# A change to a kernel

A Trainium2 kernel in Tile. Each change is traced through the code before it is run; then its result is given, and at the end why.

## The kernel

This version passes the check below. Parts that the changes do not touch are left out, as marked.

~~~python
import math
from contextlib import ExitStack
import concourse.bass as bass
import concourse.tile as tile
from concourse import mybir
from concourse.masks import make_identity
from concourse._compat import with_exitstack
F32 = mybir.dt.float32
AF = mybir.ActivationFunctionType
ALU = mybir.AluOpType
AX = mybir.AxisListType
P = 128
LN_EPS = 1e-05
DEN_EPS = 1e-06
GATE_MIN = 0.25
def bcast(ap, n):
    shape = list(ap.shape)
    return ap.unsqueeze(len(shape)).to_broadcast(shape + [n])
# ... lines 19 to 42 left out
):
    nc = tc.nc
    B, S, D = query.shape
    E0, _, F = w1.shape
    E1 = W1.shape[0]
    H = wqk.shape[1] // 2
    DH = wv.shape[1] // H
    KD = D // P
    NT = S // P
    NF = F // P
    HB = B // 2
    NG = 4
    GW = D // NG
    HD = 4
    NH1 = D // NG // HD
    RB = S // NH1
    RQ = RB // NG
    const = ctx.enter_context(tc.tile_pool(name="const", bufs=1))
    xpool = ctx.enter_context(tc.tile_pool(name="x", bufs=1))
    wpool = ctx.enter_context(tc.tile_pool(name="w", bufs=5))
    wk = ctx.enter_context(tc.tile_pool(name="wk", bufs=2))
    psum = ctx.enter_context(tc.tile_pool(name="psum", bufs=2, space=bass.MemoryType.PSUM))
    dram = ctx.enter_context(tc.tile_pool(name="dram", bufs=1, space=bass.MemoryType.DRAM))
    def ps_h(name):
        return psum.tile([P, 512], F32, tag="h", name=name, bufs=4)
    def ps_o(name):
        return psum.tile([P, D], F32, tag="o", name=name, bufs=2)
    def ps_m(shape, name):
        return psum.tile(shape, F32, tag="m", name=name, bufs=2)
    x = [xpool.tile([P, NT, D], F32, tag=f"x{b}", name=f"x{b}") for b in range(B)]
    nc.sync.dma_start(x[0], query[0].rearrange("(t p) d -> p t d", p=P))
    ident = const.tile([P, P], F32, name="ident")
    make_identity(nc, ident)
    ones = const.tile([P, P], F32, name="ones")
    nc.gpsimd.memset(ones, 1.0)
    tri = const.tile([P, P], F32, name="tri")
    nc.gpsimd.affine_select(
        out=tri, in_=ones, pattern=[[1, P]], compare_op=ALU.is_ge, fill=0.0,
        base=0, channel_multiplier=-1,
    )
    halfpi = const.tile([P, 1], F32, name="halfpi")
    nc.gpsimd.memset(halfpi, math.pi / 2)
    desc = const.tile([P, E1], F32, name="desc")
    for e in range(E1):
        nc.gpsimd.memset(desc[:, e : e + 1], float(E1 - e))
    low = const.tile([P, E1, E1], F32, name="low")
    nc.gpsimd.memset(low, 1.0)
    nc.gpsimd.affine_select(
        out=low, in_=low, pattern=[[1, E1], [-1, E1]], compare_op=ALU.is_ge, fill=0.0,
# ... lines 92 to 104 stand in the diff
    nc.sync.dma_start(Wr_sb, Wr.rearrange("(k p) e -> p k e", p=P))
    rb_sb = const.tile([P, E0], F32, name="rb_sb")
    nc.sync.dma_start(rb_sb, router_b.partition_broadcast(P))
    br_sb = const.tile([P, E1], F32, name="br_sb")
    nc.sync.dma_start(br_sb, br.partition_broadcast(P))
    modT, mrows = [], []
    with tc.tile_pool(name="mod", bufs=2) as mp:
        for l, (c, wmod) in enumerate(((c0, wmod0), (c1, wmod1))):
            cT = mp.tile([P, KD, B], F32, tag="cT", name=f"cT{l}")
            nc.sync.dma_start(cT, c.rearrange("(k p) b -> p k b", p=P))
            wm = mp.tile([P, KD, 6 * D], F32, tag="wm", name=f"wm{l}")
            nc.sync.dma_start(wm, wmod.rearrange("(k p) n -> p k n", p=P))
            sc = mp.tile([P, KD, B], F32, tag="sc", name=f"sc{l}")
            nc.scalar.activation(sc, cT, AF.Silu)
            rows = mp.tile([B, 6, D], F32, tag="rows", name=f"rows{l}")
# ... lines 120 to 147 left out
    def mod_rows(l, j, n, b, name):
        g = wk.tile([P, n, D], F32, tag=f"rows{n}", name=f"{name}{l}_{b}", bufs=2)
        nc.sync.dma_start(g, mrows[l][b, j : j + n, :].partition_broadcast(P))
        return g
    def stats(b, nm):
        st = wk.tile([P, NT, 6], F32, tag="st", name=f"st{nm}")
        mv = wk.tile([P, NT, 2], F32, tag="mv", name=f"mv{nm}")
        for t in range(NT):
            nc.vector.bn_stats(st[:, t, :], x[b][:, t, :])
            nc.vector.bn_aggr(mv[:, t, :], st[:, t, :])
        v = wk.tile([P, NT], F32, tag="var", name=f"var{nm}")
        nc.vector.tensor_scalar(v, mv[:, :, 1], LN_EPS, None, ALU.add)
        r = wk.tile([P, NT], F32, tag="rstd", name=f"rstd{nm}")
        nc.scalar.activation(r, v, AF.Sqrt)
        nc.vector.reciprocal(r, r)
        n = wk.tile([P, NT], F32, tag="newton", name=f"newton{nm}")
        nc.vector.scalar_tensor_tensor(n, r, -0.5, r, ALU.mult, ALU.mult)
        nc.vector.tensor_mul(n, n, v)
        nc.vector.scalar_tensor_tensor(r, n, 1.5, r, ALU.add, ALU.mult)
        return mv, r
    def norm_T(l, b, dst):
        mv, r = stats(b, f"{l}_{b}")
        xn = wk.tile([P, NT, D], F32, tag="xn", name=f"xn{l}_{b}", bufs=1)
        for t in range(NT):
            nc.vector.tensor_scalar(
                xn[:, t, :], x[b][:, t, :], mv[:, t, 0:1], r[:, t : t + 1],
                ALU.subtract, ALU.mult,
            )
        for k in range(KD):
            pt = ps_m([P, NT, P], f"pt{l}_{b}_{k}")
            for t in range(NT):
                nc.tensor.transpose(pt[:, t, :], xn[:, t, k * P : (k + 1) * P], ident)
            flat = pt.rearrange("p t q -> p (t q)")
            if len(dst.shape) == 4:
                flat = flat.rearrange("p (h r) -> p h r", h=dst.shape[2])
            nc.scalar.activation(
                dst[:, k], flat, AF.Identity,
                bias=modT[l][:, 0, k, b : b + 1], scale=modT[l][:, 1, k, b : b + 1],
            )
    def residual(po, gate, b, t, name):
# ... lines 188 to 306 stand in the diff
        nc.vector.tensor_mul(o, o, desc[:, :E].unsqueeze(1).to_broadcast([P, NT, E]))
        k = wk.tile([P, NT], F32, tag="rm", name=f"k{name}", bufs=4)
        nc.vector.tensor_reduce(k, o, AX.X, ALU.max)
        nc.vector.tensor_tensor(o, o, bcast(k, E), ALU.is_equal)
    class Moe:
        def __init__(self, l, batches, slots):
            self.l, self.batches = l, batches
# ... lines 314 to 404 stand in the diff
            upto = wk.tile([P, E, E], F32, tag="upto", name=f"upto{nm}", bufs=1)
            nc.vector.tensor_tensor(
                upto, low[:, :E, :E], nt.unsqueeze(1).to_broadcast([P, E, E]), ALU.mult
            )
            end = wk.tile([P, E], F32, tag="end", name=f"end{nm}")
# ... lines 410 to 457 stand in the diff
            ):
                wt = wpool.tile([P, KD * F], F32, tag="w", name=f"w{nm}_{n}")
                m = KD if kind == "k" else NF
                view = wt.rearrange("p (m f) -> p m f", m=m)
                nc.sync.dma_start(
# ... lines 463 to 470 stand in the diff
            pt = ps_m([P, KD, P], f"pxs{nm}")
            for k in range(KD):
# ... lines 473 to 478 stand in the diff
                pp = []
                for n in range(len(ws) - 1):
                    p1 = ps_h(f"p{n}_{nm}_{q}")
                    for f4 in range(4):
                        f = 4 * q + f4
                        for k in range(KD):
                            nc.tensor.matmul(
                                p1[:, f4 * P : (f4 + 1) * P], ws[n][:, k, f * P : (f + 1) * P], xT[:, k, :],
                                start=(k == 0), stop=(k == KD - 1),
                            )
                    pp.append(p1)
                nc.scalar.activation(gq, pp[0], AF.Silu if l == 0 else AF.Gelu)
                if l == 0:
                    nc.vector.tensor_mul(gq, gq, pp[1])
            po = ps_o(f"po{nm}")
# ... lines 494 to 534 stand in the diff
        for i in range(NG):
            raw = ap1.tile([P, NG, 2, GH, HD], F32, tag="s", name=f"wqraw{k}_{i}", bufs=2)
            nc.sync.dma_start(
                raw.rearrange("p w a g d -> p (w a g d)"),
                wqkvw[k * P : (k + 1) * P, i * NG * GW : (i + 1) * NG * GW],
            )
            for a in range(2):
                for d in range(HD):
# ... lines 543 to 548 stand in the diff
            norm_T(1, half * HB + i, hT[:, :, :, i, :])
            yield
        for i in range(NG):
            o = ap1.tile([P, NH1, GW], F32, tag="o", name=f"o{half}_{i}", bufs=1)
            for gh in range(2):
                nm = f"{half}_{i}_{gh}"
                q = ap1.tile([P, HD, NG, GH, NH1], F32, tag="q", name=f"q{nm}")
                qf = q.rearrange("p d w g h -> p (d w g) h")
                for hb in range(NH1 // 4):
                    pq = ps_m([P, 4, HD * NG * GH], f"pqk{nm}_{hb}")
                    for hh in range(4):
                        h = hb * 4 + hh
                        for k in range(KD):
                            nc.tensor.matmul(
                                pq[:, hh],
# ... lines 564 to 571 left out
                full = [P, GC, NH1, NH1]
                for gc in range(GH // GC):
# ... lines 574 to 576 left out
                    def part(w, d, rows):
                        v = q[:, d, w, gs, :]
                        return bcast(v, NH1) if rows else v.unsqueeze(2).to_broadcast(full)
                    far = [
                        ap1.tile(full, F32, tag="far", name=f"far{nm2}_{d}") for d in range(2)
# ... lines 582 to 606 left out
                    nc.vector.tensor_reduce(m, s, AX.X, ALU.add)
                    nc.vector.reciprocal(m, m)
                    yield
                    for d in (1, 2, 3, 0):
                        pv = far
                        if d:
                            pv = ap1.tile(full, F32, tag="pr", name=f"pv{nm2}_{d}", bufs=1)
                            nc.vector.tensor_tensor(pv, s, part(2, d, False), ALU.mult)
                            yield
                        nc.vector.tensor_reduce(ov[:, :, d, :], pv, AX.X, ALU.add)
                        yield
                    o4 = oc.rearrange("p h (g d) -> p h g d", d=HD)
                    nc.vector.tensor_tensor(o4, o4, bcast(m.rearrange("p g h -> p h g"), HD), ALU.mult)
                    nc.vector.tensor_tensor(
# ... lines 621 to 627 stand in the diff
                    nc.tensor.transpose(pt[:, hh, :], o[:, hb * 4 + hh, :], ident)
                pv = pt.rearrange("c h (b r u) -> c u b h r", b=HB, u=NG)
                for u in range(NG):
                    nc.scalar.copy(
                        owT[(u % 2) * GW : (u % 2 + 1) * GW, u // 2, :, hb * 4 : hb * 4 + 4, :],
# ... lines 633 to 673 stand in the diff
    import concourse.tile as _tile
    from concourse import mybir as _mybir
    from concourse.bass_utils import run_bass_kernel_spmd as _run
    a = {k: _np.asarray(v) for k, v in inputs.items()}
    H, D, DH = a["L0_attn_W_V"].shape
    ins = {
        "query": a["L0_attn_query"],
        "wqk": _np.concatenate([a["L0_attn_W_Q"][:, :, 0].T, a["L0_attn_W_K"][:, :, 0].T], axis=1),
        "wv": a["L0_attn_W_V"].transpose(1, 0, 2).reshape(D, H * DH),
        "wo": a["L0_attn_W_O"].transpose(2, 1, 0).reshape(H * DH, D),
# ... lines 684 to 701 left out
    for name, v in ins.items():
        v = _np.ascontiguousarray(v)
        arrays[f"in_{name}_dram"] = v
        args.append(
            nc.dram_tensor(f"in_{name}_dram", v.shape, _mybir.dt.from_np(v.dtype), kind="ExternalInput").ap()
        )
    shape = a["L0_attn_query"].shape
    args.append(nc.dram_tensor("out_0_dram", shape, F32, kind="ExternalOutput").ap())
# ... lines 710 to 713 left out
~~~

## The check

Each version is built for the chip and then run in the instruction-level simulator with its race detector on. The run must end, and the outputs must be finite and agree with the reference within bounds. A version can fail by a data race, a semaphore race, a deadlock, NaN or inf, wrong values, a read of memory that it has not written, or a refusal by the build. The simulator fills memory that was never written with NaN and refuses most reads of bytes that still belong to an earlier tile. Tile gives a tile its slot at its first write; tiles of one tag take their slots in the order in which the code first writes them, while other ready work may be reordered; a deadlock over slots is found when the kernel is built. The race detector takes semaphore waits and drains, with what follows from them, as order. Queue order serves between TensorE's matmuls and transposes, except in the row-tile case below; on another engine it does not order a compute instruction's write after an earlier compute instruction's read, whatever the distance. It also counts as data races, when nothing orders them, two engines on one PSUM bank and 32-partition quadrant, reads included; two matmuls from different row tiles of one tiling mode into one bank and quadrant; and two Pool instructions in which different Q7 cores both read or both write the same 16 partitions, the cores being counted from each operand's start partition. A wait on an engine's compute instruction covers its earlier compute instructions. Most reads of SBUF or PSUM bytes last written under another tensor's name are refused, padding included.

## Change 1, to the kernel above

~~~diff
--- before.py
+++ after.py
@@ -92,13 +92,25 @@
         base=0, channel_multiplier=0,
     )
     TH = HB * NT
+    CAP = B * NT // 2
     JMAX = 2 * TH + E0 - 1
-    iota_i = const.tile([P, JMAX], mybir.dt.int32, name="iota_i")
-    nc.gpsimd.iota(iota_i, pattern=[[1, JMAX]], base=0, channel_multiplier=0)
-    iota = const.tile([P, JMAX], F32, name="iota")
-    nc.vector.tensor_copy(iota, iota_i)
+    I32 = mybir.dt.int32
+    int_i = const.tile([P, JMAX], I32, name="int_i")
+    def counts(name, step, part):
+        nc.gpsimd.iota(int_i, pattern=[[step, JMAX]], base=0, channel_multiplier=part)
+        f = const.tile([P, JMAX], F32, name=name)
+        nc.vector.tensor_copy(f, int_i)
+        return f
+    iota = counts("iota", 1, 0)
+    slot = counts("slot", P, 1)
     thr = const.tile([P, TH], F32, name="thr")
     nc.vector.tensor_scalar(thr, iota[:, :TH], float(P), None, ALU.mult)
+    DUMP = 2 * TH * P
+    spare = const.tile([P, 2, JMAX], F32, name="spare")
+    nc.vector.tensor_scalar(spare[:, 0], slot, float(DUMP), None, ALU.add)
+    nc.vector.tensor_scalar(spare[:, 1], spare[:, 0], -1.0, None, ALU.mult)
+    cbase = const.tile([P, E1], F32, name="cbase")
+    nc.vector.tensor_scalar(cbase, iota[:, :E1], float(CAP * P), -1.0, ALU.mult, ALU.add)
     rw_sb = const.tile([P, KD, E0], F32, name="rw_sb")
     nc.sync.dma_start(rw_sb, router_w.rearrange("(k p) e -> p k e", p=P))
     Wr_sb = const.tile([P, KD, E1], F32, name="Wr_sb")
@@ -188,119 +200,131 @@
         tmp = wk.tile([P, D], F32, tag="tmp", name=name, bufs=2)
         nc.vector.tensor_mul(tmp, po, gate)
         nc.gpsimd.tensor_tensor(x[b][:, t, :], x[b][:, t, :], tmp, ALU.add)
+    W = D + 2
     slots = []
     for i in range(2):
-        hs = dram.tile([JMAX * P, D], F32, name=f"hs{i}")
-        ys = dram.tile([JMAX * P, D], F32, name=f"ys{i}")
-        init = [
-            nc.sync.dma_start(
-                hs.rearrange("(j p) d -> p j d", p=P)[:, :, k * P : (k + 1) * P],
-                ones.unsqueeze(1).to_broadcast([P, JMAX, P]),
-            ).ins
-            for k in range(KD)
-        ]
-        slots.append({"hs": hs, "ys": ys, "before": init})
-    with tc.tile_pool(name="at0", bufs=2) as ap:
-        wqk_sb = ap.tile([P, KD, 2 * H], F32, tag="wqk", name="wqk_sb", bufs=1)
-        nc.sync.dma_start(wqk_sb, wqk.rearrange("(k p) n -> p k n", p=P))
-        wv_sb = ap.tile([P, KD, H * DH], F32, tag="wv", name="wv_sb", bufs=1)
-        nc.sync.dma_start(wv_sb, wv.rearrange("(k p) n -> p k n", p=P))
-        NJ = H * DH // P
-        wo_sb = ap.tile([P, NJ, D], F32, tag="wo", name="wo_sb", bufs=1)
-        nc.sync.dma_start(wo_sb, wo.rearrange("(j p) d -> p j d", p=P))
-        for b in range(1, B):
-            nc.sync.dma_start(x[b], query[b].rearrange("(t p) d -> p t d", p=P))
-        HG = 512 // DH
-        for b in range(B):
-            hT = ap.tile([P, KD, S], F32, tag="hT0", name=f"hT0_{b}")
-            norm_T(0, b, hT)
-            ga = mod_rows(0, 2, 1, b, "ga")[:, 0]
-            pq = ps_m([P, NT, 2 * H], f"pq{b}")
-            for t in range(NT):
+        hs = dram.tile([(E1 * CAP + E1) * P, W], F32, name=f"hs{i}")
+        slots.append({"hs": hs, "before": []})
+    def clear_slots():
+        fill = fp.tile([P, W], F32, tag="xs", name="fill", bufs=3)
+        nc.gpsimd.memset(fill, 1.0)
+        for sl in slots:
+            rows = sl["hs"].rearrange("(p j) d -> p j d", p=P)
+            n = rows.shape[1] // 4
+            for k in range(4):
+                sl["before"].append(
+                    nc.scalar.dma_start(
+                        rows[:, k * n : (k + 1) * n], fill.unsqueeze(1).to_broadcast([P, n, W])
+                    ).ins
+                )
+    fp = ctx.enter_context(tc.tile_pool(name="ffn", bufs=2))
+    at0 = ExitStack()
+    ap = at0.enter_context(tc.tile_pool(name="at0", bufs=2))
+    wqk_sb = ap.tile([P, KD, 2 * H], F32, tag="wqk", name="wqk_sb", bufs=1)
+    nc.sync.dma_start(wqk_sb, wqk.rearrange("(k p) n -> p k n", p=P))
+    wv_sb = ap.tile([P, KD, H * DH], F32, tag="wv", name="wv_sb", bufs=1)
+    nc.sync.dma_start(wv_sb, wv.rearrange("(k p) n -> p k n", p=P))
+    NJ = H * DH // P
+    wo_sb = ap.tile([P, NJ, D], F32, tag="wo", name="wo_sb", bufs=1)
+    nc.sync.dma_start(wo_sb, wo.rearrange("(j p) d -> p j d", p=P))
+    for b in range(1, B):
+        nc.sync.dma_start(x[b], query[b].rearrange("(t p) d -> p t d", p=P))
+    clear_slots()
+    HG = 512 // DH
+    def attend0(b):
+        hT = ap.tile([P, KD, S], F32, tag="hT0", name=f"hT0_{b}")
+        norm_T(0, b, hT)
+        ga = mod_rows(0, 2, 1, b, "ga")[:, 0]
+        pq = ps_m([P, NT, 2 * H], f"pq{b}")
+        for t in range(NT):
+            for k in range(KD):
+                nc.tensor.matmul(
+                    pq[:, t, :], hT[:, k, t * P : (t + 1) * P], wqk_sb[:, k, :],
+                    start=(k == 0), stop=(k == KD - 1),
+                )
+        th = ap.tile([P, NT, 2 * H], F32, tag="th", name=f"th{b}")
+        nc.scalar.activation(th, pq, AF.Tanh)
+        cs = ap.tile([P, NT, 2, 2 * H], F32, tag="cs", name=f"cs{b}")
+        nc.scalar.activation(cs[:, :, 0, :], th, AF.Sin, bias=halfpi, scale=math.pi / 4)
+        nc.scalar.activation(cs[:, :, 1, :], th, AF.Sin, scale=math.pi / 4)
+        before = ap.tile([P, NT - 1, 2, H], F32, tag="before", name=f"before{b}")
+        nc.gpsimd.tensor_copy(before[:, 0], cs[:, 0, :, H:])
+        for t in range(1, NT - 1):
+            nc.gpsimd.tensor_tensor(before[:, t], before[:, t - 1], cs[:, t, :, H:], ALU.add)
+        pd = ps_m([P, NT, 2, H], f"pd{b}")
+        nc.tensor.matmul(pd, tri, cs[:, :, :, H:], start=True, stop=False)
+        nc.tensor.matmul(pd[:, 1:], ones, before, start=False, stop=True)
+        ab = ap.tile([P, NT, 2, H], F32, tag="ab", name=f"ab{b}")
+        rd = ap.tile([P, NT, H], F32, tag="rd", name=f"rd{b}")
+        for i in range(2):
+            nc.vector.tensor_mul(ab[:, :, i, :], cs[:, :, i, :H], pd[:, :, i, :])
+        nc.vector.tensor_add(rd, ab[:, :, 0, :], ab[:, :, 1, :])
+        nc.vector.tensor_scalar(rd, rd, DEN_EPS, None, ALU.add)
+        nc.vector.reciprocal(rd, rd)
+        for i in range(2):
+            nc.vector.tensor_mul(ab[:, :, i, :], cs[:, :, i, :H], rd)
+        yield
+        carry = {}
+        for t in range(NT):
+            hdT = ap.tile([P, NJ, P], F32, tag="hdT", name=f"hdT{b}_{t}")
+            for g in range(H // HG):
+                pv = ps_h(f"pv{b}_{t}_{g}")
                 for k in range(KD):
                     nc.tensor.matmul(
-                        pq[:, t, :], hT[:, k, t * P : (t + 1) * P], wqk_sb[:, k, :],
+                        pv, hT[:, k, t * P : (t + 1) * P], wv_sb[:, k, g * 512 : (g + 1) * 512],
                         start=(k == 0), stop=(k == KD - 1),
                     )
-            th = ap.tile([P, NT, 2 * H], F32, tag="th", name=f"th{b}")
-            nc.scalar.activation(th, pq, AF.Tanh)
-            cs = ap.tile([P, NT, 2, 2 * H], F32, tag="cs", name=f"cs{b}")
-            nc.scalar.activation(cs[:, :, 0, :], th, AF.Sin, bias=halfpi, scale=math.pi / 4)
-            nc.scalar.activation(cs[:, :, 1, :], th, AF.Sin, scale=math.pi / 4)
-            pd = ps_m([P, NT, 2, H], f"pd{b}")
-            for t in range(NT):
-                for u in range(t + 1):
+                kv = ap.tile([P, 2, HG, DH], F32, tag="kv", name=f"kv{b}_{t}_{g}", bufs=4)
+                for i in range(2):
+                    nc.vector.tensor_mul(
+                        kv[:, i],
+                        pv.rearrange("p (h e) -> p h e", h=HG),
+                        bcast(cs[:, t, i, H + g * HG : H + (g + 1) * HG], DH),
+                    )
+                hd = []
+                for i in range(2):
+                    pc = ps_h(f"pc{b}_{t}_{g}_{i}")
+                    if t > 0:
+                        nc.tensor.matmul(
+                            pc, ones, carry[g][:, i].rearrange("p h e -> p (h e)"),
+                            start=True, stop=False,
+                        )
                     nc.tensor.matmul(
-                        pd[:, t], tri if u == t else ones, cs[:, u, :, H:],
-                        start=(u == 0), stop=(u == t),
-                    )
-            ab = ap.tile([P, NT, 2, H], F32, tag="ab", name=f"ab{b}")
-            rd = ap.tile([P, NT, H], F32, tag="rd", name=f"rd{b}")
-            for i in range(2):
-                nc.vector.tensor_mul(ab[:, :, i, :], cs[:, :, i, :H], pd[:, :, i, :])
-            nc.vector.tensor_add(rd, ab[:, :, 0, :], ab[:, :, 1, :])
-            nc.vector.tensor_scalar(rd, rd, DEN_EPS, None, ALU.add)
-            nc.vector.reciprocal(rd, rd)
-            for i in range(2):
-                nc.vector.tensor_mul(ab[:, :, i, :], cs[:, :, i, :H], rd)
-            carry = {}
-            for t in range(NT):
-                hdT = ap.tile([P, NJ, P], F32, tag="hdT", name=f"hdT{b}_{t}")
-                for g in range(H // HG):
-                    pv = ps_h(f"pv{b}_{t}_{g}")
-                    for k in range(KD):
-                        nc.tensor.matmul(
-                            pv, hT[:, k, t * P : (t + 1) * P], wv_sb[:, k, g * 512 : (g + 1) * 512],
-                            start=(k == 0), stop=(k == KD - 1),
-                        )
-                    kv = ap.tile([P, 2, HG, DH], F32, tag="kv", name=f"kv{b}_{t}_{g}", bufs=5)
-                    for i in range(2):
-                        nc.vector.tensor_mul(
-                            kv[:, i],
-                            pv.rearrange("p (h e) -> p h e", h=HG),
-                            bcast(cs[:, t, i, H + g * HG : H + (g + 1) * HG], DH),
-                        )
-                    hd = []
-                    for i in range(2):
-                        pc = ps_h(f"pc{b}_{t}_{g}_{i}")
-                        if t > 0:
-                            nc.tensor.matmul(
-                                pc, ones, carry[g][:, i].rearrange("p h e -> p (h e)"),
-                                start=True, stop=False,
-                            )
-                        nc.tensor.matmul(
-                            pc, tri, kv[:, i].rearrange("p h e -> p (h e)"),
-                            start=(t == 0), stop=True,
-                        )
-                        hi = ap.tile([P, HG, DH], F32, tag=f"hd{i}", name=f"hd{b}_{t}_{g}_{i}")
-                        nc.vector.tensor_mul(
-                            hi,
-                            pc.rearrange("p (h e) -> p h e", h=HG),
-                            bcast(ab[:, t, i, g * HG : (g + 1) * HG], DH),
-                        )
-                        hd.append(hi)
-                    if t == 0:
-                        carry[g] = kv
-                    elif t < NT - 1:
-                        sums = ap.tile([P, 2, HG, DH], F32, tag="sums", name=f"sums{b}_{t}_{g}", bufs=4)
-                        nc.gpsimd.tensor_tensor(sums, carry[g], kv, ALU.add)
-                        carry[g] = sums
-                    nc.vector.tensor_add(hd[0], hd[0], hd[1])
-                    heads = hd[0].rearrange("p h e -> p (h e)")
-                    pt = ps_m([P, 4, P], f"pht{b}_{t}_{g}")
-                    for j in range(4):
-                        nc.tensor.transpose(pt[:, j, :], heads[:, j * P : (j + 1) * P], ident)
-                    nc.scalar.copy(hdT[:, 4 * g : 4 * g + 4, :], pt)
-                po = ps_o(f"poa{b}_{t}")
-                for j in range(NJ):
-                    nc.tensor.matmul(
-                        po, hdT[:, j, :], wo_sb[:, j, :], start=(j == 0), stop=(j == NJ - 1),
-                    )
-                residual(po, ga, b, t, f"ra{b}_{t}")
-    fp = ctx.enter_context(tc.tile_pool(name="ffn", bufs=2))
+                        pc, tri, kv[:, i].rearrange("p h e -> p (h e)"),
+                        start=(t == 0), stop=True,
+                    )
+                    hi = ap.tile([P, HG, DH], F32, tag=f"hd{i}", name=f"hd{b}_{t}_{g}_{i}")
+                    nc.vector.tensor_mul(
+                        hi,
+                        pc.rearrange("p (h e) -> p h e", h=HG),
+                        bcast(ab[:, t, i, g * HG : (g + 1) * HG], DH),
+                    )
+                    hd.append(hi)
+                if t == 0:
+                    carry[g] = kv
+                elif t < NT - 1:
+                    sums = carry[g]
+                    if t == 1:
+                        sums = ap.tile([P, 2, HG, DH], F32, tag="sums", name=f"sums{b}_{g}", bufs=2)
+                    nc.gpsimd.tensor_tensor(sums, carry[g], kv, ALU.add)
+                    carry[g] = sums
+                nc.vector.tensor_add(hd[0], hd[0], hd[1])
+                heads = hd[0].rearrange("p h e -> p (h e)")
+                pt = ps_m([P, 4, P], f"pht{b}_{t}_{g}")
+                for j in range(4):
+                    nc.tensor.transpose(pt[:, j, :], heads[:, j * P : (j + 1) * P], ident)
+                nc.scalar.copy(hdT[:, 4 * g : 4 * g + 4, :], pt)
+                if g == 0:
+                    yield
+            po = ps_o(f"poa{b}_{t}")
+            for j in range(NJ):
+                nc.tensor.matmul(
+                    po, hdT[:, j, :], wo_sb[:, j, :], start=(j == 0), stop=(j == NJ - 1),
+                )
+            residual(po, ga, b, t, f"ra{b}_{t}")
+            yield
     SYNC = mybir.DependencyInfo(mybir.DependencyClass.Sync, mybir.DependencyReason.DATA)
     SPE = mybir.EngineType.SP
-    PAD = TH // 2
     def first_max(v, E, m, o, name):
         nc.vector.tensor_reduce(m, v, AX.X, ALU.max)
         nc.vector.tensor_tensor(o, v, bcast(m, E), ALU.is_equal)
@@ -314,91 +338,134 @@
             self.nm = nm = f"{l}_{batches[0]}"
             self.E = E0 if l == 0 else E1
             self.C = 2 if l == 0 else 1
-            self.J = self.C * TH + self.E - 1
+            self.TH = len(batches) * NT
+            self.J = self.C * self.TH + self.E - 1
             self.slots = slots
-            self.hs, self.ys = slots["hs"], slots["ys"]
-        def route(self):
+            self.hs = slots["hs"]
+            self.before = slots["before"]
+            slots["before"] = self.loads = []
+            self.ys = dram.tile([DUMP + self.J * P, D], F32, name=f"ys{nm}")
+            self.scattered, self.results = [], []
+            self.run_ = None
+        def route(self, i):
             l, E, C, nm = self.l, self.E, self.C, self.nm
             r_sb, b_sb = (rw_sb, rb_sb) if l == 0 else (Wr_sb, br_sb)
-            ht = fp.tile([P, TH, D], F32, tag="ht", name=f"ht{nm}", bufs=1)
-            acc = [
-                fp.tile([P, PAD + TH, E], F32, tag=f"acc{i}", name=f"acc{i}_{nm}", bufs=1)
-                for i in range(3)
+            b = self.batches[i]
+            bm = f"{l}_{b}"
+            ht = [
+                fp.tile([P, NT, W], F32, tag=f"ht{c}", name=f"ht{c}_{bm}", bufs=2 - c) for c in range(C)
             ]
-            for a in acc:
-                nc.gpsimd.memset(a[:, :PAD, :], 0.0)
-            ch = [fp.tile([P, TH, E], F32, tag=f"ch{i}", name=f"ch{i}_{nm}", bufs=1) for i in range(C)]
-            self.gp = [fp.tile([P, TH], F32, tag=f"gp{i}", name=f"gp{i}_{nm}", bufs=2) for i in range(C)]
-            for i, b in enumerate(self.batches):
-                bm = f"{l}_{b}"
-                ts_ = slice(i * NT, (i + 1) * NT)
-                ss = mod_rows(l, 3, 2, b, "ss")
-                mv, r = stats(b, f"f{bm}")
+            h0 = ht[0]
+            ss = mod_rows(l, 3, 2, b, "ss")
+            mv, r = stats(b, f"f{bm}")
+            for t in range(NT):
+                h = h0[:, t, :D]
+                nc.vector.scalar_tensor_tensor(
+                    h, x[b][:, t, :], mv[:, t, 0:1], ss[:, 1], ALU.subtract, ALU.mult
+                )
+                nc.vector.scalar_tensor_tensor(h, h, r[:, t : t + 1], ss[:, 0], ALU.mult, ALU.add)
+            if C == 2:
+                nc.gpsimd.tensor_copy(ht[1][:, :, :D], h0[:, :, :D])
+            for c in range(C):
                 for t in range(NT):
-                    h = ht[:, i * NT + t, :]
-                    nc.vector.scalar_tensor_tensor(
-                        h, x[b][:, t, :], mv[:, t, 0:1], ss[:, 1], ALU.subtract, ALU.mult
-                    )
-                    nc.vector.scalar_tensor_tensor(h, h, r[:, t : t + 1], ss[:, 0], ALU.mult, ALU.add)
-                yield
-                hT = wk.tile([P, KD, S], F32, tag="xn", name=f"hTr{bm}", bufs=1)
+                    tt = i * NT + t
+                    nc.gpsimd.tensor_scalar(
+                        ht[c][:, t, D : D + 1], slot[:, tt : tt + 1], float(c * TH * P), None, ALU.add
+                    )
+            yield
+            hT = wk.tile([P, KD, S], F32, tag="xn", name=f"hTr{bm}", bufs=1)
+            for k in range(KD):
+                pt = ps_m([P, NT, P], f"ptr{bm}_{k}")
+                for t in range(NT):
+                    nc.tensor.transpose(pt[:, t, :], h0[:, t, k * P : (k + 1) * P], ident)
+                nc.scalar.copy(hT[:, k], pt.rearrange("p t q -> p (t q)"))
+            pl = ps_m([P, NT, E], f"pl{bm}")
+            for t in range(NT):
                 for k in range(KD):
-                    pt = ps_m([P, NT, P], f"ptr{bm}_{k}")
-                    for t in range(NT):
-                        nc.tensor.transpose(pt[:, t, :], ht[:, i * NT + t, k * P : (k + 1) * P], ident)
-                    nc.scalar.copy(hT[:, k], pt.rearrange("p t q -> p (t q)"))
-                pl = ps_m([P, NT, E], f"pl{bm}")
-                for t in range(NT):
-                    for k in range(KD):
-                        nc.tensor.matmul(
-                            pl[:, t, :], hT[:, k, t * P : (t + 1) * P], r_sb[:, k, :],
-                            start=(k == 0), stop=(k == KD - 1),
-                        )
-                yield
-                z = wk.tile([P, NT, E], F32, tag="z", name=f"z{bm}")
-                nc.vector.tensor_tensor(z, pl, b_sb.unsqueeze(1).to_broadcast([P, NT, E]), ALU.add)
-                now = acc[0][:, PAD + i * NT : PAD + (i + 1) * NT, :]
-                m = [g[:, ts_] for g in self.gp]
-                o = [c_[:, ts_, :] for c_ in ch]
-                if l == 0:
-                    s = wk.tile([P, NT], F32, tag="rs", name=f"s{b}")
-                    nc.vector.tensor_reduce(s, z, AX.X, ALU.max)
-                    nc.vector.tensor_tensor(z, z, bcast(s, E), ALU.subtract)
-                    nc.scalar.activation(z, z, AF.Exp)
-                    nc.vector.tensor_reduce(s, z, AX.X, ALU.add)
-                    nc.vector.reciprocal(s, s)
-                    nc.vector.tensor_mul(z, z, bcast(s, E))
-                    first_max(z, E, m[0], o[0], f"a{b}")
-                    nc.vector.scalar_tensor_tensor(z, o[0], -2.0, z, ALU.mult, ALU.add)
-                    first_max(z, E, m[1], o[1], f"b{b}")
-                    nc.vector.tensor_add(now, o[0], o[1])
-                    nc.vector.tensor_add(s, m[0], m[1])
-                    nc.vector.reciprocal(s, s)
-                    for q in m:
-                        nc.vector.tensor_mul(q, q, s)
-                else:
-                    nc.scalar.activation(z, z, AF.Exp, scale=-1.0)
-                    nc.vector.tensor_scalar(z, z, 1.0, None, ALU.add)
-                    nc.vector.reciprocal(z, z)
-                    first_max(z, E, m[0], o[0], f"c{b}")
-                    nc.vector.tensor_copy(now, o[0])
-                yield
-            src, dst, other = acc
-            for n in range(TH.bit_length() - 1):
-                sh = 1 << n
-                nc.vector.tensor_add(
-                    dst[:, PAD:, :], src[:, PAD:, :], src[:, PAD - sh : PAD - sh + TH, :]
-                )
-                src, dst, other = (dst, other, src) if n == 0 else (dst, src, other)
-            pre = src[:, PAD - 1 : PAD - 1 + TH, :]
-            pk = ps_m([P, TH, E], f"pk{nm}")
-            nc.tensor.matmul(pk, tri, acc[0][:, PAD:, :], start=True, stop=False)
-            nc.tensor.matmul(pk, ones, pre, start=False, stop=True)
+                    nc.tensor.matmul(
+                        pl[:, t, :], hT[:, k, t * P : (t + 1) * P], r_sb[:, k, :],
+                        start=(k == 0), stop=(k == KD - 1),
+                    )
+            yield
+            z = wk.tile([P, NT, E], F32, tag="z", name=f"z{bm}")
+            nc.vector.tensor_tensor(z, pl, b_sb.unsqueeze(1).to_broadcast([P, NT, E]), ALU.add)
+            m = [
+                wk.tile([P, NT], F32, tag=f"top{c}", name=f"top{c}_{bm}", bufs=2) for c in range(C)
+            ]
+            ch = [
+                wk.tile([P, NT, E], F32, tag=f"ch{c}", name=f"ch{c}_{bm}", bufs=2) for c in range(C)
+            ]
+            if l == 0:
+                s = wk.tile([P, NT], F32, tag="rs", name=f"s{b}")
+                nc.vector.tensor_reduce(s, z, AX.X, ALU.max)
+                nc.vector.tensor_tensor(z, z, bcast(s, E), ALU.subtract)
+                nc.scalar.activation(z, z, AF.Exp)
+                nc.vector.tensor_reduce(s, z, AX.X, ALU.add)
+                nc.vector.reciprocal(s, s)
+                nc.vector.tensor_mul(z, z, bcast(s, E))
+                first_max(z, E, m[0], ch[0], f"a{b}")
+                nc.vector.scalar_tensor_tensor(z, ch[0], -2.0, z, ALU.mult, ALU.add)
+                first_max(z, E, m[1], ch[1], f"b{b}")
+                now = wk.tile([P, NT, E], F32, tag="now", name=f"now{bm}", bufs=2)
+                nc.vector.tensor_add(now, ch[0], ch[1])
+                nc.vector.tensor_add(s, m[0], m[1])
+                nc.vector.reciprocal(s, s)
+                for c in range(C):
+                    nc.vector.tensor_mul(ht[c][:, :, D + 1], m[c], s)
+            else:
+                nc.scalar.activation(z, z, AF.Exp, scale=-1.0)
+                nc.vector.tensor_scalar(z, z, 1.0, None, ALU.add)
+                nc.vector.reciprocal(z, z)
+                first_max(z, E, m[0], ch[0], f"c{b}")
+                now = ch[0]
+                nc.vector.tensor_copy(ht[0][:, :, D + 1], m[0])
+            pre = fp.tile([P, NT + 1, E], F32, tag=f"pre{E}", name=f"pre{bm}", bufs=3)
+            if i == 0:
+                nc.vector.memset(pre[:, 0], 0.0)
+            else:
+                nc.vector.tensor_copy(pre[:, 0], self.run_)
+            for t in range(NT):
+                nc.vector.tensor_add(pre[:, t + 1], pre[:, t], now[:, t])
+            self.run_ = pre[:, NT]
+            pk = ps_m([P, NT, E], f"pk{bm}")
+            nc.tensor.matmul(pk, tri, now, start=True, stop=False)
+            nc.tensor.matmul(pk, ones, pre[:, :NT], start=False, stop=True)
+            yield
+            rank = wk.tile([P, NT, E], F32, tag="rank", name=f"rank{bm}", bufs=2)
+            nc.vector.tensor_tensor(
+                rank, pk, cbase[:, :E].unsqueeze(1).to_broadcast([P, NT, E]), ALU.add
+            )
+            at = wk.tile([P, NT, E], F32, tag="at", name=f"at{bm}", bufs=2)
+            pos = []
+            for c in range(C):
+                nc.vector.tensor_mul(at, ch[c], rank)
+                p_ = fp.tile([P, NT], I32, tag=f"pos{c}", name=f"pos{c}_{bm}", bufs=3)
+                with nc.allow_low_precision("whole numbers"):
+                    nc.vector.tensor_reduce(p_, at, AX.X, ALU.add)
+                pos.append(p_)
+            for t in range(NT):
+                for c in range(C):
+                    ins = nc.gpsimd.indirect_dma_start(
+                        out=self.hs,
+                        out_offset=bass.IndirectOffsetOnAxis(ap=pos[c][:, t : t + 1], axis=0),
+                        in_=ht[c][:, t, :],
+                        in_offset=None,
+                    ).ins
+                    for d in self.before:
+                        tc.add_manual_dep(ins, d.name, SYNC, reason="slots are free")
+                    tc.declare_no_dep(ins, group=f"sc{nm}", reason="each row has its own slot")
+                    tc.add_to_no_dep_group(f"sc{nm}", ins)
+                    self.scattered.append(ins)
+            yield
+        def table(self):
+            E, J, nm = self.E, self.J, self.nm
             pn = ps_m([P, E], f"pn{nm}")
-            nc.tensor.matmul(pn, ones, src[:, PAD + TH - 1, :], start=True, stop=True)
+            nc.tensor.matmul(pn, ones, self.run_, start=True, stop=True)
+            n = wk.tile([P, E], F32, tag="cnt", name=f"cnt{nm}", bufs=1)
+            nc.vector.tensor_copy(n, pn)
             cmp_ = wk.tile([P, E, TH], F32, tag="cmp", name=f"cmp{nm}", bufs=1)
             nc.vector.tensor_tensor(
-                cmp_, bcast(pn, TH), thr.unsqueeze(1).to_broadcast([P, E, TH]), ALU.is_gt
+                cmp_, bcast(n, TH), thr.unsqueeze(1).to_broadcast([P, E, TH]), ALU.is_gt
             )
             nt = wk.tile([P, E], F32, tag="nt", name=f"nt{nm}")
             nc.vector.tensor_reduce(nt, cmp_, AX.X, ALU.add)
@@ -410,48 +477,39 @@
             nc.vector.tensor_reduce(end, upto, AX.X, ALU.add)
             base = wk.tile([P, E], F32, tag="base", name=f"base{nm}")
             nc.vector.tensor_sub(base, end, nt)
-            nc.vector.tensor_scalar(base, base, float(P), -1.0, ALU.mult, ALU.add)
-            rank = fp.tile([P, TH, E], F32, tag="rank", name=f"rank{nm}", bufs=1)
-            nc.vector.tensor_tensor(rank, pk, base.unsqueeze(1).to_broadcast([P, TH, E]), ALU.add)
-            self.pos = []
-            for i in range(C):
-                nc.vector.tensor_mul(ch[i], ch[i], rank)
-                p_ = fp.tile([P, TH], mybir.dt.int32, tag=f"pos{i}", name=f"pos{i}_{nm}", bufs=2)
-                with nc.allow_low_precision("whole numbers"):
-                    nc.vector.tensor_reduce(p_, ch[i], AX.X, ALU.add)
-                self.pos.append(p_)
-            J = self.J
-            past = wk.tile([1, J, E], F32, tag="past", name=f"past{nm}", bufs=1)
-            nc.vector.tensor_tensor(
-                past, bcast(iota[0:1, :J], E), end[0:1].unsqueeze(1).to_broadcast([1, J, E]), ALU.is_ge
-            )
-            which = wk.tile([1, J], F32, tag="which", name=f"which{nm}", bufs=1)
-            nc.vector.tensor_reduce(which, past, AX.X, ALU.add)
-            self.which = fp.tile([1, J], mybir.dt.int32, tag="whichi", name=f"whichi{nm}", bufs=2)
-            nc.vector.tensor_scalar(self.which, which, float(E - 1), None, ALU.min)
-            yield
-            self.scattered, self.loads = [], []
-            for t in range(TH):
-                for i in range(C):
-                    ins = nc.gpsimd.indirect_dma_start(
-                        out=self.hs,
-                        out_offset=bass.IndirectOffsetOnAxis(ap=self.pos[i][:, t : t + 1], axis=0),
-                        in_=ht[:, t, :],
-                        in_offset=None,
-                    ).ins
-                    for s in self.slots["before"]:
-                        tc.add_manual_dep(ins, s.name, SYNC, reason="slots are free")
-                    tc.declare_no_dep(ins, group=f"sc{nm}", reason="each row has its own slot")
-                    tc.add_to_no_dep_group(f"sc{nm}", ins)
-                    self.scattered.append(ins)
-                if t % 4 == 3:
-                    yield
+            full = [P, J, E]
+            def of_tile(v, op, rows, dst, name, weigh=None):
+                t_ = wk.tile(full, F32, tag="past", name=f"{name}{nm}", bufs=1)
+                nc.vector.tensor_tensor(
+                    t_, bcast(rows[:, :J], E), v.unsqueeze(1).to_broadcast(full), op
+                )
+                if weigh is not None:
+                    nc.vector.tensor_tensor(t_, t_, weigh.unsqueeze(1).to_broadcast(full), ALU.mult)
+                nc.vector.tensor_reduce(dst, t_, AX.X, ALU.add)
+            which = wk.tile([P, J], F32, tag="which", name=f"which{nm}", bufs=1)
+            of_tile(end, ALU.is_ge, iota, which, "past")
+            self.tab = fp.tile([P, 2, J], I32, tag=f"tab{E}", name=f"tab{nm}", bufs=2)
+            nc.vector.tensor_scalar(self.tab[:, 0], which, float(E - 1), None, ALU.min)
+            nc.vector.tensor_scalar(nt, nt, -1.0, float(CAP), ALU.mult, ALU.add)
+            skip = wk.tile([P, J], F32, tag="skip", name=f"skip{nm}", bufs=1)
+            of_tile(end, ALU.is_ge, iota, skip, "rows", weigh=nt)
+            nc.vector.tensor_add(skip, skip, iota[:, :J])
+            nc.vector.tensor_scalar(self.tab[:, 1], skip, float(P), None, ALU.mult)
+            lim = wk.tile([P, E], F32, tag="lim", name=f"lim{nm}", bufs=1)
+            nc.vector.scalar_tensor_tensor(lim, base, float(P), n, ALU.mult, ALU.add)
+            self.used = fp.tile([P, J], F32, tag=f"used{E}", name=f"used{nm}", bufs=2)
+            of_tile(lim, ALU.is_lt, slot, self.used, "lim")
+            of_tile(base, ALU.is_lt, iota, skip, "bef")
+            nc.vector.tensor_sub(self.used, self.used, skip)
         def tile(self, j):
             l, nm = self.l, f"{self.nm}_{j}"
-            e = nc.values_load(
-                self.which[0:1, j : j + 1], engines=[SPE], min_val=0, max_val=self.E - 1,
-                skip_runtime_bounds_check_because="a count of at most E, cut to E - 1",
-            )
+            e, row = [
+                nc.values_load(
+                    self.tab[0:1, i, j : j + 1], engines=[SPE], min_val=0, max_val=top,
+                    skip_runtime_bounds_check_because="a count of at most E, and its rows",
+                )
+                for i, top in enumerate((self.E - 1, (self.E * CAP + self.E - 1) * P))
+            ]
             ws = []
             for n, (src, kind) in enumerate(
                 ((w1, "k"), (w3, "k"), (w2, "f")) if l == 0 else ((W1, "k"), (W2, "f"))
@@ -463,8 +521,8 @@
                     view, src[bass.ds(e, 1)].rearrange("o (m p) f -> p (o m) f", p=P)
                 )
                 ws.append(view)
-            xs = fp.tile([P, D], F32, tag="xs", name=f"xs{nm}", bufs=2)
-            ld = nc.sync.dma_start(xs, self.hs[j * P : (j + 1) * P, :]).ins
+            xs = fp.tile([P, W], F32, tag="xs", name=f"xs{nm}", bufs=3)
+            ld = nc.sync.dma_start(xs, self.hs[bass.ds(row, P), :]).ins
             self.loads.append(ld)
             for s in self.scattered:
                 tc.add_manual_dep(ld, s.name, SYNC, reason="rows of the slots")
@@ -473,6 +531,12 @@
                 nc.tensor.transpose(pt[:, k, :], xs[:, k * P : (k + 1) * P], ident)
             xT = fp.tile([P, KD, P], F32, tag="xT", name=f"xT{nm}", bufs=2)
             nc.scalar.copy(xT, pt)
+            place = fp.tile([P, 1], F32, tag="place", name=f"place{nm}", bufs=4)
+            nc.vector.scalar_tensor_tensor(
+                place, xs[:, D : D + 1], spare[:, 1, j : j + 1], self.used[:, j : j + 1], ALU.add, ALU.mult
+            )
+            to = fp.tile([P, 1], I32, tag="to", name=f"to{nm}", bufs=4)
+            nc.vector.tensor_tensor(to, place, spare[:, 0, j : j + 1], ALU.add)
             g = fp.tile([P, NF, P], F32, tag="g", name=f"g{nm}", bufs=2)
             for q in range(NF // 4):
                 gq = g[:, 4 * q : 4 * q + 4, :].rearrange("p f t -> p (f t)")
@@ -494,41 +558,67 @@
             for f in range(NF):
                 nc.tensor.matmul(po, g[:, f, :], ws[-1][:, f, :], start=(f == 0), stop=(f == NF - 1))
             y = fp.tile([P, D], F32, tag="y", name=f"y{nm}", bufs=2)
-            nc.scalar.copy(y, po)
-            nc.sync.dma_start(self.ys[j * P : (j + 1) * P, :], y)
-        def combine(self):
-            l = self.l
-            for i, b in enumerate(self.batches):
-                gb = mod_rows(l, 5, 1, b, "gb")[:, 0]
-                for t in range(NT):
-                    tt = i * NT + t
-                    for c in range(self.C):
-                        yg = fp.tile([P, D], F32, tag="yg", name=f"yg{l}_{b}_{t}_{c}", bufs=2)
-                        nc.gpsimd.indirect_dma_start(
-                            out=yg,
-                            out_offset=None,
-                            in_=self.ys,
-                            in_offset=bass.IndirectOffsetOnAxis(ap=self.pos[c][:, tt : tt + 1], axis=0),
-                        )
-                        nc.vector.scalar_tensor_tensor(
-                            yg, yg, self.gp[c][:, tt : tt + 1], gb, ALU.mult, ALU.mult
-                        )
-                        nc.gpsimd.tensor_tensor(x[b][:, t, :], x[b][:, t, :], yg, ALU.add)
-                if l == 1:
-                    nc.sync.dma_start(out[b].rearrange("(t p) d -> p t d", p=P), x[b])
-        def run(self, steps, n):
+            nc.scalar.mul(y, po, xs[:, D + 1 : D + 2])
+            ins = nc.gpsimd.indirect_dma_start(
+                out=self.ys,
+                out_offset=bass.IndirectOffsetOnAxis(ap=to, axis=0),
+                in_=y,
+                in_offset=None,
+            ).ins
+            tc.declare_no_dep(ins, group=f"ys{self.nm}", reason="each result has its own row")
+            tc.add_to_no_dep_group(f"ys{self.nm}", ins)
+            self.results.append(ins)
+        def combine(self, i):
+            l, C, b = self.l, self.C, self.batches[i]
+            gb = mod_rows(l, 5, 1, b, "gb")[:, 0]
+            TP = NT // C
+            for u in range(C):
+                yl = fp.tile([P, C, TP, D], F32, tag="yl", name=f"yl{l}_{b}_{u}", bufs=2)
+                for c in range(C):
+                    r0 = c * TH * P + i * S + u * TP * P
+                    ld = nc.sync.dma_start(
+                        yl[:, c], self.ys[r0 : r0 + TP * P, :].rearrange("(t p) d -> p t d", p=P)
+                    ).ins
+                    for s in self.results:
+                        tc.add_manual_dep(ld, s.name, SYNC, reason="results of all tiles")
+                if C == 2:
+                    nc.vector.tensor_add(yl[:, 0], yl[:, 0], yl[:, 1])
+                nc.vector.tensor_mul(
+                    yl[:, 0], yl[:, 0], gb.unsqueeze(1).to_broadcast([P, TP, D])
+                )
+                xb = x[b][:, u * TP : (u + 1) * TP, :]
+                nc.vector.tensor_add(xb, xb, yl[:, 0])
+            if l == 1:
+                nc.sync.dma_start(out[b].rearrange("(t p) d -> p t d", p=P), x[b])
+        def run(self, steps, n, first=0):
             for j in range(self.J):
                 self.tile(j)
-                for _ in range(n):
-                    next(steps, None)
+                if j >= first:
+                    for _ in range(n):
+                        next(steps, None)
             for _ in steps:
                 pass
-            self.slots["before"] = self.loads
     first, second = list(range(HB)), list(range(HB, B))
     even, odd = list(range(0, B, 2)), list(range(1, B, 2))
     GH = NH1 // 2
     GC = 4
     CW = GH * HD
+    def chain(*parts):
+        for p in parts:
+            yield from p
+    def drain(steps):
+        for _ in steps:
+            pass
+    m0, m1 = Moe(0, first, slots[0]), Moe(0, second, slots[1])
+    for b in first:
+        drain(attend0(b))
+        drain(m0.route(b))
+    a1 = chain(*(chain(attend0(b), m1.route(b - HB)) for b in second))
+    for _ in range(5):
+        next(a1)
+    m0.table()
+    m0.run(a1, 2)
+    at0.close()
     ap1 = ctx.enter_context(tc.tile_pool(name="at1", bufs=2))
     wq_sb = ap1.tile([P, KD, NG, 2, HD, NG, GH], F32, tag="wq", name="wq_sb", bufs=1)
     for k in range(KD):
@@ -543,6 +633,17 @@
                     nc.gpsimd.tensor_copy(wq_sb[:, k, i, a, d], raw[:, :, a, :, d])
     wout_sb = ap1.tile([P, KD, D], F32, tag="wout", name="wout_sb", bufs=1)
     nc.sync.dma_start(wout_sb, wout.rearrange("(k p) d -> p k d", p=P))
+    def attend_out(half, i, owT):
+        b = 2 * i + half
+        ga = mod_rows(1, 2, 1, b, "ga")[:, 0]
+        for t in range(HB):
+            po = ps_o(f"pao{b}_{t}")
+            for k in range(KD):
+                nc.tensor.matmul(
+                    po, owT[:, k, t].rearrange("p h r -> p (h r)"), wout_sb[:, k, :],
+                    start=(k == 0), stop=(k == KD - 1),
+                )
+            residual(po, ga, b, t, f"rao{b}_{t}")
     def attend(half, owTs):
         hT = ap1.tile([P, KD, NH1, HB, RB], F32, tag="hTa", name=f"hTa{half}", bufs=1)
         for i in range(HB):
@@ -621,7 +722,7 @@
                         o4, o4, q[:, :, 3, gs, :].rearrange("p d g h -> p h g d"), ALU.mult
                     )
                     yield
-            owT = ap1.tile([P, KD, HB, NH1, RQ], F32, tag="owT", name=f"owT{half}_{i}", bufs=4)
+            owT = ap1.tile([P, KD, HB, NH1, RQ], F32, tag="owT", name=f"owT{half}_{i}", bufs=3)
             for hb in range(NH1 // 4):
                 pt = ps_m([GW, 4, P], f"pot{half}_{i}_{hb}")
                 for hh in range(4):
@@ -633,41 +734,35 @@
                         pv[:, u],
                     )
                 yield
-            owTs.append(owT)
-    def attend_out(half, owTs):
-        for i in range(NG):
-            b = 2 * i + half
-            ga = mod_rows(1, 2, 1, b, "ga")[:, 0]
-            for t in range(HB):
-                po = ps_o(f"pao{b}_{t}")
-                for k in range(KD):
-                    nc.tensor.matmul(
-                        po, owTs[i][:, k, t].rearrange("p h r -> p (h r)"), wout_sb[:, k, :],
-                        start=(k == 0), stop=(k == KD - 1),
-                    )
-                residual(po, ga, b, t, f"rao{b}_{t}")
-    m0, m1 = Moe(0, first, slots[0]), Moe(0, second, slots[1])
-    for _ in m0.route():
-        pass
-    m0.run(m1.route(), 1)
-    m0.combine()
-    owA, owB = [], []
+            owTs[i] = owT
+            if half == 1 or 2 * i < HB:
+                attend_out(half, i, owT)
+                yield
+    owA, owB = {}, {}
+    for i in range(HB):
+        m0.combine(i)
+    m1.table()
     m1.run(attend(0, owA), 11)
-    m1.combine()
     m2, m3 = Moe(1, even, slots[0]), Moe(1, odd, slots[1])
+    for i in range(HB):
+        m1.combine(i)
     steps = attend(1, owB)
     for _ in range(HB):
         next(steps)
-    attend_out(0, owA)
-    for _ in m2.route():
-        pass
+    for i in range(HB // 2, HB):
+        attend_out(0, i, owA[i])
+    for i in range(HB):
+        drain(m2.route(i))
+    m2.table()
     m2.run(steps, 16)
-    m2.combine()
-    attend_out(1, owB)
-    for _ in m3.route():
-        pass
+    for i in range(HB):
+        m2.combine(i)
+    for i in range(HB):
+        drain(m3.route(i))
+    m3.table()
     m3.run(iter(()), 0)
-    m3.combine()
+    for i in range(HB):
+        m3.combine(i)
 def kernel(**inputs):
     import numpy as _np
     import concourse.bacc as _bacc
~~~

### Trace

1. Hunks in order.
- Constants: `CAP`, `DUMP`, `slot`, `spare`, `cbase`; `int_i` is written twice.
- Slots and layer-0 attention: `hs` becomes `[(E1*CAP+E1)*P, D+2]`, filled by `clear_slots`. `ffn` opens before `at0`. `attend0` is a generator; `pd` takes two matmuls; `kv` bufs 4, `sums` bufs 2.
- `Moe.__init__`, `route(i)`: a `ys` per Moe, per-batch `ht0`, `ht1`, `pre`, `pos`, scatter into `hs`.
- `table`: `tab`, `used`, `lim`, `skip`.
- `tile`: a second `values_load`, dynamic `row`, `xs` bufs 3, `place`, `to`.
- Result scatter into `ys`, `combine(i)` with `yl`, new driver, `at0.close()`.
- `attend_out` per batch, `owT` bufs 3, new tail order.

2. Sizes. `b = 2*i + half` with NG=4 gives B=8, HB=4. Two `GW` halves fill the 128 partitions of `owT`, so GW=64, D=256, KD=2, W=258. `attend_out` loops `t` over HB tiles, so NT=4, S=512, TH=CAP=16, DUMP=4096. E0, E1, F, H and DH are not printed; `low[:, :E, :E]` implies E0 ≤ E1.

3. Names and fill. `clear_slots` names `fp`, which is bound before the call. Each partition owns 17·E1 rows and `n` is a quarter of that, so the fill is complete when 4 divides E1. With E1=8, 136 = 4·34. E1's value is left out. `int_i` is a tile, so Tile orders the second `iota` after the first copy.

4. Is `pd` still the causal sum? `before[:, t]` sums tiles 0..t. The first matmul (`start=True`) writes all of `pd` and sets its bits; the second adds `ones·before` onto `pd[:, 1:]`. Tile 3 receives tiles 0..2, as before. The Trainium skill's "PSUM — Partial Sum Buffer" states that a matmul without the first flag adds where the bit is set. One group occupies the bank. The chained Pool adds all start at partition 0.

5. `kv` and `sums` slots. The `if g == 0: yield` and the old `sums` bufs=4 point to two groups. At t=0, kv(0,0) and kv(0,1) are held. At t=1, kv(1,0) is the third and kv(1,1) the fourth, and each add into `sums` frees two. `sums` needs one tile per group, which is 2. At t=2 the in-place add follows the `pc` matmul that reads the old carry, a tracked write-after-read. At t=3 it is only read. Both counts fit.

6. Scatter positions. `rank = pk + e*2048 - 1`, with `pk` the inclusive count: `tri·now` plus `ones·pre[:, :NT]`, where `pre[:, 0]` is zero or the previous `run_`. An expert gets each of the 2048 tokens at most once, so positions stay in e·2048..e·2048+2047 and are unique. Columns :D, D and D+1 of each `ht[c]` are all written before the scatter.

7. `table` by hand, with n0=300, n1=0, n2=130. Then nt=3,0,2, end=3,3,5, base=0,3,3, lim=300,384,514.
- j=2: which=0, row=256.
- j=3: `iota >= end` holds for experts 0 and 1, so which=2 and skip=13+16+3=32, row=32·128 = 2·CAP·P.
- j=4: row=33·128. `slot`=512+p is below 514 for p<2. Every later expert has base ≥5 and counts once in "lim" and once in "bef", which cancels. So `used` is 1 for p=0,1 only.
- Past the end: skip = E·16 + j − total with total ≥ C·16 and j ≤ C·16+E−2, so at most E·16+E−2, inside `hs` and under `top`.
`base` is formed before `nt` is overwritten, and `skip` is reused only after `tab[:, 1]`.

8. Result rows. `to = (id − spare0)·used + spare0` is `id` for a used row and `DUMP + j*P + p` otherwise, below `DUMP + J*P`. All values are whole numbers far below 2^24. Unused rows hold 1.0 or finite layer-0 data and land in dump rows, unique per j and p. The id is `c*2048 + tt*128 + p`. `combine` reads from `c*2048 + i*512 + u*TP*128`: for C=2, i=3, u=1, c=1 that is rows 3840..4095, tiles 14 and 15, matching `x[b][:, 2:4]`. For C=1, rows 2048..4095 are neither written nor read. The gate weight is applied once, by `nc.scalar.mul(y, po, xs[:, D+1:D+2])`, a per-partition scale on a PSUM read, which the Trainium skill's "ScalarE: Activation LUTs" allows as a pointer operand.

9. DRAM order. Queue order does not order these DMAs, so each edge is checked. `slots["before"] = self.loads = []` hands the same list on, so m2 waits for all of m0's loads and m3 for m1's; both lists are full when m2 and m3 route. `tile` loads wait on `self.scattered`, complete because `m0.run` drains `a1` before `m1.table()`. `yl` loads wait on `self.results` through "results of all tiles".

10. Slots held over yields. Tag "m" has 2 slots: `pl` or `pk` holds one while `tile` cycles `pt` through the other. `pre` needs the previous tile plus the new one out of 3. The five `next(a1)` calls stay inside `attend0(4)`, which has 9 yields, so `m0.table()` reads `run_` before m1 makes any `pre`. `ga` holds one "rows1" slot and `tile` takes none. `ht1` (bufs 1) is freed by its own scatters. For `owT`, owA[0] and owA[1] are consumed at once; owA[2] and owA[3] hold two of three slots and are read before `attend(1)` writes its first. No cycle appears.

11. Order on `x`. `attend(0)` normalises x0..x3 after `m0.combine`, then adds into x0 and x2. After `m1.combine`, four `next(steps)` normalise x4..x7, and only then `attend_out(0, 2..3)` changes x4 and x6. m2 routes the even batches, all updated. `attend(1)` updates x1, x3, x5, x7 within `m2.run`, before m3 routes.

12. Space. `at0` now overlaps `ffn`. With H·DH=1024, `at0` is about 70 KiB: wv 8, wo 8, hT0 8, kv 16, sums 8, hd 8, hdT 8, plus small tiles. The printed `at1` tags come to about 78 KiB, so `at1` with `ffn` remains the peak. There `ht` falls from 16 to 12.1 KiB, `yl` 8 replaces `yg` 2, `xs` gains 1, `owT` loses 4, `acc` goes, and small `wk` and `const` tags come. The net is near zero; the total cannot be formed without F. PSUM tags are unchanged at 8 banks.

13. Builder checks. `to` is int32 from a plain add, not a reduction; the only reduction into int32 sits under `allow_low_precision`. Two register loads per tile on SP replace one; the Trainium skill does not say how many may be live.

14. Weighing. No fault follows from the printed lines. What remains possible rests on unprinted values or builder behaviour: SBUF or register room, and E1 not divisible by 4. The riskiest new access is the plain `yl` load of rows written by indirect scatters freed of mutual order; it is closed by `tc.add_manual_dep(ld, s.name, SYNC, reason="results of all tiles")`, with coverage shown in steps 7 and 8. The version is expected to pass.

Verdict before the run: it passes the check (chance of passing: 66 in 100).

### Result

The version passed the check. It also gave the right result on a Trainium2 chip.

## Why change 1 passed

A near version failed with a data race:

~~~text
RaceCondition: Single-core race (core 0)
WRITE(ys0_0_245) without proper synchronization with prior op WRITE(ys0_0_245) that updates DMASW1_49 to 208, but this WRITE only waited on DMASW1_49 >= 192. Both are SDMA packets (numbered per (queue, engine) ring, over the whole run, in the order their producers registered them): prior is packet #97 on SWDGE queue 0 (qPoolDynamic) engine 4; current is packet #98 on SWDGE queue 0 (qPoolDynamic) engine 4: same ring (engine 4), but no packet from #97 up to (not including) #98 carries DMB or WB, and a bit on the later packet itself orders nothing before it. Remedy: DMB or WB on the earlier packe [cut]
[cut]
~~~

From that version to this one:

~~~diff
--- before.py
+++ after.py
@@ -107,7 +107,7 @@
     nc.vector.tensor_scalar(thr, iota[:, :TH], float(P), None, ALU.mult)
     DUMP = 2 * TH * P
-    spare = const.tile([P, 2], F32, name="spare")
-    nc.vector.tensor_scalar(spare[:, 0:1], slot[:, 0:1], float(DUMP), None, ALU.add)
-    nc.vector.tensor_scalar(spare[:, 1:2], spare[:, 0:1], -1.0, None, ALU.mult)
+    spare = const.tile([P, 2, JMAX], F32, name="spare")
+    nc.vector.tensor_scalar(spare[:, 0], slot, float(DUMP), None, ALU.add)
+    nc.vector.tensor_scalar(spare[:, 1], spare[:, 0], -1.0, None, ALU.mult)
     cbase = const.tile([P, E1], F32, name="cbase")
     nc.vector.tensor_scalar(cbase, iota[:, :E1], float(CAP * P), -1.0, ALU.mult, ALU.add)
@@ -345,5 +345,5 @@
             self.before = slots["before"]
             slots["before"] = self.loads = []
-            self.ys = dram.tile([DUMP + P, D], F32, name=f"ys{nm}")
+            self.ys = dram.tile([DUMP + self.J * P, D], F32, name=f"ys{nm}")
             self.scattered, self.results = [], []
             self.run_ = None
@@ -534,8 +534,8 @@
             place = fp.tile([P, 1], F32, tag="place", name=f"place{nm}", bufs=4)
             nc.vector.scalar_tensor_tensor(
-                place, xs[:, D : D + 1], spare[:, 1:2], self.used[:, j : j + 1], ALU.add, ALU.mult
+                place, xs[:, D : D + 1], spare[:, 1, j : j + 1], self.used[:, j : j + 1], ALU.add, ALU.mult
             )
             to = fp.tile([P, 1], I32, tag="to", name=f"to{nm}", bufs=4)
-            nc.vector.tensor_tensor(to, place, spare[:, 0:1], ALU.add)
+            nc.vector.tensor_tensor(to, place, spare[:, 0, j : j + 1], ALU.add)
             g = fp.tile([P, NF, P], F32, tag="g", name=f"g{nm}", bufs=2)
             for q in range(NF // 4):
~~~

The weakest point is the result scatter into `self.ys`. `tc.declare_no_dep(ins, group=f"ys{self.nm}", reason="each result has its own row")` removes the order between these scatters. That is sound only if no two of them that nothing else orders write one row.

From the code, `to = (id − spare0)·used + spare0`. A used row goes to its token id below `DUMP`. An unused row goes to `spare[:, 0, j]` = `DUMP + j*P + p`, which differs for every tile and partition and lies inside `[DUMP + self.J * P, D]`.

The near version had the same no-dep lines, but built `spare` from `slot[:, 0:1]`. Every tile then sent its unused partition p to row `DUMP + p`. The message reports two writes to `ys0_0_245`: packets #97 and #98 on one ring, with a wait of 192 where 208 was needed, one DMA's 16 short. The pair is likely the result scatters of two consecutive `tile` calls of `m0`.

The Trainium skill's "DMA: Bandwidth & Descriptors" states that two DMAs on one engine and queue are not ordered, and that only the completion semaphore orders them. The message agrees. `combine` never reads the dump rows, so the near version's overlap was likely harmless on a chip (not run).

The trace in hindsight. Step 8 decided it: unused rows go to `DUMP + j*P + p`, "unique per j and p". It did not tie this to the no-dep group on `ys`, and step 14 ranked the `yl` load as riskiest instead.

Step 12 is false in "The printed `at1` tags come to about 78 KiB": they sum to 72 (wq 8, s 2, wout 2, hTa 16, o 4, q 16, far 8, pr 4, owT 12). Reaching 78 needs tiles from left-out lines.

Steps 5 and 12 rested on the guess H·DH=1024, and step 3 on the unprinted E1. The pass settles SBUF room, the register loads on SP and the fill's coverage of the rows read.

To carry over. When indirect scatters to one DRAM tile are freed from mutual order by `declare_no_dep`, work out the destination of the unused or padding rows too. Where such rows are written, they must differ across all DMAs of the group that nothing else orders, and the tile must be sized for them.
